# A change to a kernel

A Trainium2 kernel in raw Bass. Each change is traced through the code before it is run; then its result is given, and at the end why.

## The kernel

This version passes the check below. Parts that the changes do not touch are left out, as marked.

~~~python
from contextlib import ExitStack
import concourse.bass as bass
from concourse import mybir
F32 = mybir.dt.float32
F32R = mybir.dt.float32r
F16 = mybir.dt.float16
I32 = mybir.dt.int32
U32 = mybir.dt.uint32
# ... lines 9 to 15 stand in the diff
def plan(table_rows):
# ... lines 17 to 23 stand in the diff
        if n - 1 in onehot:
            continue
        if runs and runs[-1][-1] == n - 1 and len(runs[-1]) < MAX_ROUND:
# ... lines 27 to 33 stand in the diff
    pieces = []
    for m in range(nv - 1):
        pieces.append((triu(m, m + 1), min(half, nv - 1 - m), m // per_chunk, m % per_chunk * half, 1))
    for n in range(half):
        pieces.append((triu(n, nv - half + n), 1, (nv - 1) // per_chunk, (nv - 1) % per_chunk * half + n, 1))
        m = nv - half + n
        while m < nv - 1:
            cnt = min(nv - 1 - m, per_chunk - m % per_chunk)
            pieces.append((triu(n, m + 1), cnt, m // per_chunk, m % per_chunk * half + n + nv - m - 1, half - 1))
            m += cnt
    return pieces
def dlrm_tower(nc, r_dense, ids, tables, W1, b1, W2, b2, W3, out):
    B, NT = ids.shape
    D = r_dense.shape[1]
    F1, F2 = W1.shape[1], W2.shape[1]
    NV = NT + 1
    HALF = (NV - 1) // 2
    PAIRS = NV * HALF
    TILES = B // P
    UNITS = TILES // 2
    END = UNITS - 1
    Q = 2 * P
    NJ, NI = 4, P // 4
    F1C, F2C = F1 // P, F2 // P
    PC = -(-PAIRS // P)
# ... lines 59 to 70 stand in the diff
    dense_round = [r for r in range(NR) if 0 in rounds[r]][0]
    V = tables[onehot[0]].shape[0]
# ... lines 73 to 79 stand in the diff
    SHUFFLED = 16 * (PC + 1)
    WEIGHTS = 16 * (len(w1_pieces) + 5)
    dots = nc.dram_tensor("dots", (2, NV, NV, Q), F32, kind="Internal").ap()
    dots_last = nc.dram_tensor("dots_last", (2, NV, NV, P), F32, kind="Internal").ap()
    ids_rows = nc.dram_tensor("ids_rows", (UNITS, K, Q), F16, kind="Internal").ap()
    with ExitStack() as ctx:
        def sb(name, shape, dt):
            return ctx.enter_context(nc.sbuf_tensor(name, shape, dt))
        def psum(name, shape, dt):
            return ctx.enter_context(nc.psum_tensor(name, shape, dt))
        def sem(name):
            return ctx.enter_context(nc.semaphore(name))
        T = sb("T", [P, 3, P, NV], F32)
        tab_hi = sb("tab_hi", [P, K, CH, D], F32R)
        tab_lo = sb("tab_lo", [P, K, CH, D], F32R)
        hot = sb("hot", [P, 2, CH, Q], F32R)
        rows = sb("rows", [P, 2, len(flat), D], F32)
        gram = sb("gram", [P, 2, NV, Q // NJ], F32)
        pairs = sb("pairs", [P, 2, PC, Q], F32)
        dense = sb("dense", [P, 2, Q], F32)
        w1 = sb("w1", [P, PC + 1, F1], F32)
        w2 = sb("w2", [P, F1C, F2], F32)
        w3 = sb("w3", [P, F2], F32)
        bias1 = sb("bias1", [P, F1C], F32)
        bias2 = sb("bias2", [P, F2], F32)
# ... lines 105 to 115 stand in the diff
        def table_at(region, first):
            return region[:, first:first + CH * D].rearrange("p (c d) -> p c d", c=CH)
        gram_flat = gram[:].rearrange("p s n q -> p (s n q)")
# ... lines 119 to 126 stand in the diff
        steps = gram_ps[:, 1, 500:500 + CH]
        ids_first_landed = sem("ids_first_landed")
        ids_landed = sem("ids_landed")
# ... lines 130 to 136 stand in the diff
        shuffled = [sem(f"shuffled{i}") for i in range(2)]
        dots_last_stored = [sem(f"dots_last_stored{l}") for l in range(2)]
        shuffled_last = [[sem(f"shuffled_last{l}_{c}") for c in range(PC)] for l in range(2)]
        stored = sem("stored")
        ident_zero = sem("ident_zero")
# ... lines 142 to 147 stand in the diff
        ids_turned = sem("ids_turned")
        ids_t_ready = sem("ids_t_ready")
        ids_spread = sem("ids_spread")
        ids_relative = sem("ids_relative")
        hi_ready = sem("hi_ready")
        lo_ready = sem("lo_ready")
        hot_ready = sem("hot_ready")
        hot_looked = sem("hot_looked")
        turned = sem("turned")
        look_free = sem("look_free")
        dense_ready = sem("dense_ready")
        steps_ready = sem("steps_ready")
        gram_done = sem("gram_done")
        gram_free = sem("gram_free")
        l1_done = sem("l1_done")
        h1_ready = sem("h1_ready")
        l2_done = sem("l2_done")
        biased = sem("biased")
        y_ready = sem("y_ready")
        ids_v = ids.rearrange("(p t) f -> p t f", p=P)
        dense_v = r_dense.rearrange("(p t) d -> p t d", p=P)
        def second(u):
            return 1 + u % 2
        def T_tile(u, l):
            return T[:, l * second(u)]
# ... lines 173 to 189 stand in the diff
                        ("turn", u, 1, 2), ("look", u + 1, 2), ("turn", u, 1, 3), ("turn", u, 1, 4)]
            return [("turn", u, 1, 0), ("turn", u, 1, 1), ("look", u + 1, 0), ("turn", u, 1, 2), ("look", u + 1, 1),
                    ("turn", u, 1, 3), ("turn", u, 1, 4), ("look", u + 1, 2)]
        def second_half(u):
            if u > 0:
                return [("look", u + 1, g) for g in (3, 4, 5)] + [("turn", u + 1, 0, r) for r in range(NR)]
            return [("turn", u + 1, 0, 0), ("turn", u + 1, 0, 1), ("look", u + 1, 3), ("turn", u + 1, 0, 2),
                    ("turn", u + 1, 0, 3), ("look", u + 1, 4), ("turn", u + 1, 0, 4), ("look", u + 1, 5)]
        START = [("look", 0, 0), ("look", 0, 1), ("turn", 0, 0, 0), ("look", 0, 2), ("turn", 0, 0, 1),
                 ("look", 0, 3), ("turn", 0, 0, 2), ("look", 0, 4), ("turn", 0, 0, 3), ("turn", 0, 0, 4),
                 ("look", 0, 5)]
        order = list(START)
        for u in range(END):
# ... lines 203 to 209 stand in the diff
            return [mlp_ps[:, 1].rearrange("p f q -> p (f q)"), gram_ps[:, 0], gram_ps[:, 1],
                    mlp_ps[:, 0].rearrange("p f q -> p (f q)"), look_ps[:, 3]][j]
        def ids_bank(g):
            return [mlp_ps[:, 1].rearrange("p f q -> p (f q)"), gram_ps[:, 0], gram_ps[:, 1],
# ... lines 214 to 222 left out
        def dots_store(rows_dram, j, first, end):
            at = 64 * (j // 2) + NV * (j % 2)
            return (rows_dram.rearrange("m n (j i) -> m n j i", j=NJ)[:, :, j],
                    gram[at:at + NV, j % 2, :, first:end])
        def pairs_load(rows_dram, c, dst):
            samples, step = rows_dram.shape[2], NV + 1
            count = min(MC, NV - 1 - MC * c)
            src = rows_dram.rearrange("m n s -> (m n s)")[(MC * c * step + 1) * samples:
                                                          ((MC * c + count) * step + 1) * samples]
            src = src.rearrange("(m x) -> m x", m=count)[:, 0:HALF * samples]
            return dst[0:count * HALF], src.rearrange("m (k s) -> m k s", k=HALF)
        def far_load(rows_dram, dst):
            first, step = (NV - HALF) * NV, NV + 1
            return (dst[KP - HALF:KP],
                    rows_dram.rearrange("m n s -> (m n) s")[first:first + (HALF - 1) * step + 1:step])
# ... lines 238 to 240 left out
        def last_pairs(l, c):
            return pairs[0:KP, END % 2, c, l * P:(l + 1) * P]
        block = ctx.enter_context(nc.Block())
# ... lines 244 to 250 stand in the diff
                sp.dma_start(raw[k][VP16:VP], src[VP16:VP]).then_inc(raw_landed[k], 16)
            def load_dense(u, l):
                t = 2 * u + l
# ... lines 254 to 264 stand in the diff
                        sp.dma_start(w1[r:r + step * (cnt - 1) + 1:step, c, :], W1[w_row:w_row + cnt, :]
                                     ).then_inc(weights_landed, 16)
            def load_small_weights():
                sp.dma_start(w1[:, PC, :], W1[PAIRS:PAIRS + D, :]).then_inc(weights_landed, 16)
                with nc.allow_non_contiguous_dma(reason="a few hundred words"):
                    sp.dma_start(bias1[:], b1.rearrange("(c p) -> p c", p=P)).then_inc(weights_landed, 16)
                sp.dma_start(w3[:], W3.rearrange("f o -> o f").to_broadcast([P, F2])).then_inc(weights_landed, 16)
                sp.dma_start(bias2[:], b2.rearrange("(o f) -> o f", o=1).to_broadcast([P, F2])).then_inc(weights_landed, 16)
            def shuffle(u):
                if u >= 2:
                    sp.wait_ge(shuffled[u % 2], SHUFFLED * (u // 2))
                sp.wait_ge(gram_free, 2 * BLOCKS * (u + 1))
                for j in range(NJ):
                    sp.dma_start(*dots_store(dots[u % 2], j, 0, 2 * NI)).then_inc(dots_stored, 16)
                if u >= 2:
                    sp.wait_ge(l1_done, 2 * (u - 1))
                sp.wait_ge(dots_stored, STORED * (u + 1))
                for c in range(PC):
                    sp.dma_start(*pairs_load(dots[u % 2], c, pairs[0:KP, u % 2, c])).then_inc(shuffled[u % 2], 16)
                sp.dma_start(*far_load(dots[u % 2], pairs[0:KP, u % 2, PC - 1])).then_inc(shuffled[u % 2], 16)
            def shuffle_last(l, groups, chunks):
                sp.wait_ge(gram_free, BLOCKS * (2 * END + l + 1))
                for j in groups:
                    sp.dma_start(*dots_store(dots_last[l], j, l * NI, (l + 1) * NI)).then_inc(dots_last_stored[l], 16)
                if l == 0:
                    sp.wait_ge(l1_done, 2 * (END - 1))
                sp.wait_ge(dots_last_stored[l], STORED)
                for c in chunks:
                    sp.dma_start(*pairs_load(dots_last[l], c, last_pairs(l, c))).then_inc(shuffled_last[l][c], 16)
                if l == 0:
# ... lines 295 to 318 stand in the diff
                    sp.wait_ge(lo_ready, lo_count(WHOLE[1]))
# ... lines 320 to 325 stand in the diff
            sp.wait_ge(y_ready, 2 * UNITS)
            sp.dma_start(out.rearrange("(p t) o -> p (t o)", p=P), y[:]).then_inc(stored, 16)
            sp.wait_ge(stored, 16)
        @block.gpsimd
        def _(pool):
            nc.gpsimd.memset(ident[:], 0.0).then_inc(ident_zero, 1)
            pool.wait_ge(ident_zero, 1)
            nc.gpsimd.affine_select(out=ident[:], in_=ident[:], compare_op=ALU.not_equal, fill=1.0, base=0,
# ... lines 334 to 346 stand in the diff
                        looked(5), looked(6), (turned, NR * (t + 1) + 5), (l1_done, 2 * u),
                        *(dots[:2] + late[:2] + dots[2:] + late[2:] if u + 1 < END else dots + late),
                        (turned, NR * (t + 2) + 3), (turned, NR * (t + 2) + 5)]
            def keep_pace(t, i):
                if t == 0:
                    if i == 14:
                        pool.wait_ge(hot_looked, 2)
                elif t == 1:
                    if i in (1, 4, 8, 12, 14):
                        pool.wait_ge(hot_looked, {1: 2, 4: 4, 8: 6, 12: 8, 14: 9}[i])
                elif t == 2:
                    if i == 4:
                        pool.wait_ge(gram_done, 3)
                    elif i in (1, 8, 12, 15):
                        pool.wait_ge(hot_looked, {1: 10, 8: 12, 12: 14, 15: 16}[i])
                elif t == 3:
                    if i in (1, 12):
# ... lines 364 to 386 stand in the diff
                        pool.indirect_dma_start(
                            rows[:, t % 2, place[n], :], None, tables[n - 1],
                            bass.IndirectOffsetOnAxis(ap=index[:, n - 1:n].bitcast(U32), axis=0),
                        ).then_inc(rows_landed[t % 2][r], 16)
# ... lines 391 to 393 left out
        def _(dve):
            def split(k):
                dve.wait_ge(hi_ready, hi_count(k))
                if k in WHOLE:
                    dve.wait_ge(hot_looked, look_count(0, k))
                for c in range(0, CH, 2):
                    minus = nc.vector.tensor_tensor(tab_lo[:VP, k, c:c + 2], raw[k][:VP, c:c + 2],
# ... lines 401 to 425 stand in the diff
                    dve.wait_ge(l1_done, 2 * (u - 1))
                dve.wait_ge(look_free, use_of["turn", u, l, dense_round] + 1)
                if u == END:
                    dst = dense[:, u % 2, l * P:(l + 1) * P].rearrange("p (g s i) -> p g s i", g=2, s=2)
                else:
                    dst = dense[:, u % 2].rearrange("p (g s l i) -> p l g s i", g=2, s=2, l=2)[:, l]
                nc.vector.tensor_copy(dst, T_tile(u, l)[:, :, 0].rearrange("p (g i s) -> p g s i", g=2, s=2)
                                      ).then_inc(dense_ready, 1)
            def gram_out(u, l, parts=range(BLOCKS)):
                if u == 0 and l == 0:
                    dve.wait_ge(lo_ready, len(in_turn))
                if u > 0 and l == 0 and 0 in parts:
                    dve.wait_ge(dots_stored, STORED * u)
                for b in parts:
                    first, end = pieces(u, l)[b]
                    dve.wait_ge(gram_done, BLOCKS * (2 * u + l) + b + 1)
                    nc.vector.tensor_copy(gram[:, :, :, l * NI + first:l * NI + end],
                                          gram_ps[:, b % 2, 0:2 * (end - first) * NV]
                                          .rearrange("p (i s n) -> p s n i", s=2, n=NV)).then_inc(gram_free, 1)
            def y_out(u):
# ... lines 446 to 449 left out
                nc.vector.tensor_tensor(sums, sums, bias2[:].rearrange("p (l f) -> p l f", l=1).to_broadcast([P, 2, F2]),
# ... lines 451 to 455 left out
            def last_y_out(l):
                dve.wait_ge(l2_done, UNITS + l)
                if l == 0:
                    nc.vector.tensor_tensor(last_l2(l), last_l2(l), bias2[:], ALU.add).then_inc(biased, 1)
                    dve.wait_ge(biased, UNITS)
                nc.vector.scalar_tensor_tensor(last_l2(l), last_l2(l), 0.0, w3[:], ALU.max, ALU.mult,
                                               accum_out=y[:, 2 * END + l:2 * END + l + 1]).then_inc(y_ready, 1)
            nc.vector.memset(ids_hot[:, K * TILES:], 0.0).then_inc(ids_hot_ready, 1)
            nc.vector.memset(hot[:VP, 1, 0:2].bitcast(F32), 0.0).then_inc(zeros_ready, 1)
            dve.wait_ge(ident_ready, 1)
            nc.vector.tensor_copy(ident_half, ident[0:K, 0:K].rearrange("p (k o) -> p k o", o=1).to_broadcast([K, K, P])
                                  ).then_inc(ident_half_ready, 1)
            dve.wait_ge(ids_landed, 16)
# ... lines 469 to 475 stand in the diff
            split(looked_first[3])
            compare(0, 2)
            compare(0, 3)
            split(looked_first[5])
# ... lines 480 to 492 stand in the diff
            compare(1, 1)
            gram_out(0, 0, (2, 3))
            split(WHOLE[0])
            for at in range(2, 7):
                compare(1, at)
            dense_out(0, 1)
            gram_out(0, 1, (0, 1))
            compare(1, 7)
            gram_out(0, 1, (2, 3))
            split(WHOLE[1])
            compare(1, 8)
            split(WHOLE[2])
            compare(1, 9)
# ... lines 506 to 511 stand in the diff
                compare(u + 1, 3)
                gram_out(u, 0, (2, 3))
                compare(u + 1, 4)
                compare(u + 1, 5)
                compare(u + 1, 6)
                compare(u + 1, 7)
                dense_out(u, 1)
                if u + 1 < END:
                    gram_out(u, 1, (0, 1))
# ... lines 521 to 532 stand in the diff
            dense_out(END, 1)
            gram_out(END, 1)
            y_out(END - 1)
# ... lines 536 to 538 left out
        def _(act):
            def hi_out(k):
                act.wait_ge(raw_landed[k], 32)
# ... lines 542 to 557 stand in the diff
                if len(ks) == 1:
                    nc.scalar.copy(T_unit(u)[:, :, :, n0], src[:, 0:Q].rearrange("p (l q) -> p l q", l=2)
                                   ).then_inc(look_free, 1)
                else:
                    n1 = onehot[ks[1]] + 1
# ... lines 563 to 569 stand in the diff
                nc.scalar.copy(T_tile(u, l)[:, :, n:n + cnt].rearrange("p q n -> p n q"),
                               look_ps[:, bank_of(("turn", u, l, r)), 0:cnt * P].rearrange("p (n q) -> p n q", n=cnt)
                               ).then_inc(look_free, 1)
            def h1_out(u, half):
# ... lines 574 to 578 left out
                for f in l1_order(u)[half * F1C // 2:(half + 1) * F1C // 2]:
                    by_sample = h1[:, f].rearrange("p (l g i s) -> p g s l i", l=2, g=2, s=2)
                    by_pair = mlp_ps[:, f // 2, f % 2].rearrange("p (g s l i) -> p g s l i", g=2, s=2, l=2)
                    for g in range(2):
                        relu = nc.scalar.activation(by_sample[:, g], by_pair[:, g], ACT.Relu, bias=bias1[:, f:f + 1])
                    relu.then_inc(h1_ready, 1)
            def last_h1_out(l):
                for step in range(F1C if l else F1C // 2):
                    act.wait_ge(l1_done, 2 * END + 2 * l + step + 1)
                    for f in ([step] if l else [2 * step, 2 * step + 1]):
                        nc.scalar.activation(h1[:, f, l * P:(l + 1) * P].rearrange("p (g i s) -> p g s i", g=2, s=2),
                                             last_l1(l, f).rearrange("p (g s i) -> p g s i", g=2, s=2),
                                             ACT.Relu, bias=bias1[:, f:f + 1]).then_inc(h1_ready, 1)
# ... lines 592 to 597 left out
                for c in chunks:
                    act.dma_start(*pairs_load(dots_last[1], c, last_pairs(1, c))).then_inc(shuffled_last[1][c], 16)
                act.dma_start(*far_load(dots_last[1], last_pairs(1, PC - 1))).then_inc(shuffled_last[1][PC - 1], 16)
# ... lines 601 to 607 stand in the diff
            look_out(0, 0)
            for g in range(4):
                cnt = min(2, UNITS - 1 - 2 * g)
# ... lines 611 to 626 stand in the diff
            turn_out(0, 0, 3)
            turn_out(0, 0, 4)
            look_out(0, 5)
            turn_out(0, 1, 0)
            turn_out(0, 1, 1)
            look_out(1, 0)
            turn_out(0, 1, 2)
            look_out(1, 1)
# ... lines 635 to 641 stand in the diff
            turn_out(1, 0, 2)
            turn_out(1, 0, 3)
            look_out(1, 4)
            turn_out(1, 0, 4)
            look_out(1, 5)
            for u in range(1, END):
# ... lines 648 to 654 left out
                look_out(u + 1, 2)
                if u == 1:
                    h1_out(u - 1, 0)
# ... lines 658 to 665 stand in the diff
                    turn_out(u + 1, 0, r)
            turn_out(END, 1, 0)
            turn_out(END, 1, 1)
# ... lines 669 to 678 left out
        def _(pe):
            def take_bank(key):
                if use_of[key] >= RING:
                    pe.wait_ge(look_free, use_of[key] - RING + 1)
                return bank_of(key)
# ... lines 684 to 690 stand in the diff
                        pe.wait_ge(raw_landed[k], 32)
                        for c in range(CH):
                            mm = pe.matmul(dst, raw[k][:VP, c], hot[:VP, slot, c].bitcast(F32),
# ... lines 694 to 700 stand in the diff
                        for half, w in enumerate((tab_hi, tab_lo)):
                            mm = pe.matmul(dst, w[:VP, k, c], hot[:VP, slot, c],
                                           start=(c == 0 and half == 0), stop=(c == CH - 1 and half == 1))
                    mm.then_inc(hot_looked, 1)
# ... lines 705 to 713 stand in the diff
                t = 2 * u + l
                if b == 0:
                    pe.wait_ge(look_free, use_of["turn", u, l, NR - 1] + 1)
                    if l == 0:
                        pe.wait_ge(look_free, use_of["look", u, len(looks(u)) - 1] + 1)
# ... lines 719 to 727 stand in the diff
                    for g in range(2):
                        at = (i - first) * 2 * NV
                        mm = pe.matmul(gram_ps[64 * g:64 * g + 2 * NV, b % 2, at:at + 2 * NV], src[:, g, i],
                                       src[:, g, i], start=True, stop=True)
                mm.then_inc(gram_done, 1)
            def layer1(u, first, end):
                for i in range(first, end):
# ... lines 735 to 742 left out
                    if u > 0 and c == 0 and f == 2:
                        pe.wait_ge(h1_ready, F1C * u)
                    kk = P if c == PC else KP
                    rhs = dense[:, u % 2] if c == PC else pairs[:kk, u % 2, c]
                    mm = pe.matmul(mlp_ps[:, f * 2 // F1C, f % 2], w1[:kk, c, f * P:(f + 1) * P], rhs,
# ... lines 748 to 750 left out
            def layer2(u, tiles=range(2)):
                pe.wait_ge(h1_ready, F1C * (u + 1))
                for l in tiles:
                    for c in range(F1C):
                        mm = pe.matmul(mlp_ps[:, 0, l], h1[:, c, l * P:(l + 1) * P], w2[:, c],
                                       start=(c == 0), stop=(c == F1C - 1))
                if l == 1:
                    mm.then_inc(l2_done, 1)
            def last_layer1(l):
                def product(f, c, first):
                    if c == PC:
                        rhs, kk = dense[:, END % 2, l * P:(l + 1) * P], P
# ... lines 763 to 765 left out
                    return pe.matmul(last_l1(l, f), w1[:kk, c, f * P:(f + 1) * P], rhs,
                                     start=(c == first), stop=(c == PC - 1))
                pe.wait_ge(dense_ready, 2 * END + l + 1)
                if l == 0:
                    for f in range(F1C):
# ... lines 771 to 775 left out
                for f in range(F1C):
                    product(f, PC, PC)
                for c in range(PC):
                    for f in range(F1C):
# ... lines 780 to 782 left out
            def last_layer2(l):
                for c in range(F1C):
                    pe.wait_ge(h1_ready, F1C * (END + l) + c + 1)
                    mm = pe.matmul(last_l2(l), h1[:, c, l * P:(l + 1) * P], w2[:, c],
                                   start=(c == 0 and l == 0), stop=(c == F1C - 1))
                mm.then_inc(l2_done, 1)
            def idle_products(n, wide):
                zeros = hot[:VP, 1, 0:wide].rearrange("p c q -> p (c q)")
                for _ in range(n):
                    mm = pe.matmul(look_ps[:, 2, 0:wide * Q], hot[:VP, 1, 0, 0:P], zeros, start=True, stop=True)
                return mm
            def turn_ids(t, dst):
                return pe.transpose(dst, ids_hot[:, t * K:t * K + P], ident[:])
# ... lines 796 to 809 stand in the diff
                    mm.then_inc(ids_spread, 1)
# ... lines 811 to 817 stand in the diff
                if at == 3 or t == TILES - 1:
                    mm.then_inc(ids_turned, 1)
            look(0, 1)
# ... lines 821 to 829 left out
            pe.wait_ge(ids_t_ready, UNITS)
# ... lines 831 to 850 left out
            for u in range(1, END):
# ... lines 852 to 882 left out
                for r in range(3, NR):
# ... lines 884 to 900 left out
            pe.wait_ge(y_ready, 2 * (UNITS - 1))
# ... lines 902 to 906 left out
def kernel(**inputs):
# ... lines 908 to 913 left out
    for name in _INS:
        a = _np.ascontiguousarray(inputs[name])
        arrays[f"in_{name}_dram"] = a
        args.append(nc.dram_tensor(f"in_{name}_dram", a.shape, _mybir.dt.from_np(a.dtype), kind="ExternalInput").ap())
    out = nc.dram_tensor("out_0_dram", (inputs['r_dense'].shape[0], 1), _mybir.dt.float32, kind="ExternalOutput").ap()
# ... lines 919 to 921 left out
~~~

## The check

Each version is built for the chip and then run in the instruction-level simulator with its race detector on. The run must end, and the outputs must be finite and agree with the reference within bounds. A version can fail by a data race, a semaphore race, a deadlock, NaN or inf, wrong values, a read of memory that it has not written, or a refusal by the build. The simulator fills memory that was never written with NaN and refuses most reads of bytes that still belong to an earlier tile. The race detector takes semaphore waits and drains, with what follows from them, as order. Queue order serves between TensorE's matmuls and transposes, except in the row-tile case below; on another engine it does not order a compute instruction's write after an earlier compute instruction's read, whatever the distance. It also counts as data races, when nothing orders them, two engines on one PSUM bank and 32-partition quadrant, reads included; two matmuls from different row tiles of one tiling mode into one bank and quadrant; and two Pool instructions in which different Q7 cores both read or both write the same 16 partitions, the cores being counted from each operand's start partition. A wait on an engine's compute instruction covers its earlier compute instructions. Most reads of SBUF or PSUM bytes last written under another tensor's name are refused, padding included.

## Change 1, to the kernel above

~~~diff
--- before.py
+++ after.py
@@ -9,7 +9,7 @@
 ALU = mybir.AluOpType
 ACT = mybir.ActivationFunctionType
 P = 128
-ONEHOT = 10
+ONEHOT = 11
 RING = 4
 MAX_ROUND = 4
 BLOCKS = 4
@@ -17,7 +17,7 @@
     nt = len(table_rows)
     least = min(table_rows)
     small = [f for f in range(nt) if table_rows[f] == least]
-    first = ONEHOT - 7
+    first = ONEHOT - 8
     onehot = sorted(small[-7:] + small[:first])
     runs = []
     for n in range(nt + 1):
@@ -27,7 +27,9 @@
             runs[-1].append(n)
         else:
             runs.append([n])
-    return onehot, runs[1:] + runs[:1]
+    rounds = runs[1:] + runs[:1]
+    added = [f for f in small if f not in onehot and any(r[0] == f + 1 and len(r) > 1 for r in rounds)][-1]
+    return onehot + [added], rounds, [[n for n in r if n != added + 1] for r in rounds]
 def pair_weight_pieces(nv, half, per_chunk):
     def triu(n, m):
         return n * nv - n * (n + 1) // 2 + m - n - 1
@@ -59,12 +61,19 @@
     MC = NV // PC
     KP = MC * HALF
     K = ONEHOT
-    LOOKS_FIRST = ((1, 0), (3, 2), (5, 4), (6, 7), (8,), (9,))
-    LOOKS = ((0, 2), (4, 6), (7, 8), (9, 1), (3,), (5,))
-    WHOLE = (1, 3, 5)
-    LEADING = (0, 1, 2, 3, 4, 6, 5, 7, 8, 9)
+    LOOKS_FIRST = ((7, 0), (8, 1), (9, 2), (3, 4), (5,), (6,))
+    LOOKS_SECOND = ((0, 1), (2, 3), (4, 5), (6, 7), (8,), (9,))
+    LOOKS = ((0, 1), (2, 3), (4, 5), (6, 7), (8, 9), (10,))
+    FEW = 10
+    ADDED = 2
+    WHOLE = (7, 8, 9)
+    LATE = 10
+    LEADING = (0, 7, 1, 8, 2, 3, 9, 4, 5, 6, 10)
+    BATCH = 3
+    BATCHES = 3
     IDS_PLACE = 7
-    onehot, rounds = plan([t.shape[0] for t in tables])
+    onehot, rounds_more, rounds_less = plan([t.shape[0] for t in tables])
+    rounds = rounds_more
     NR = len(rounds)
     flat = [n for r in rounds for n in r]
     place = {n: i for i, n in enumerate(flat)}
@@ -73,7 +82,7 @@
     CH = 8
     VP = V // CH
     VP16 = VP // 16 * 16
-    assert VP * CH == V and VP <= P and V <= 2048 and D == P and F1C == 4 and F2C == 2 and K % 2 == 0
+    assert VP * CH == V and VP <= P and V <= 2048 and D == P and F1C == 4 and F2C == 2 and K == FEW + 1
     assert NV % 2 == 1 and MC * PC == NV and KP <= P and 18 * NV <= 500 and dense_round == NR - 1
     w1_pieces = pair_weight_pieces(NV, HALF, MC)
     STORED = 16 * NJ
@@ -105,11 +114,12 @@
         h1 = sb("h1", [P, F1C, Q], F32)
         y = sb("y", [P, TILES], F32)
         ids_all = sb("ids_all", [P, TILES, NT], I32)
-        ids_first = sb("ids_first", [P, NT], I32)
-        ids_near = sb("ids_near", [P, 2, K, Q], F16)
+        ids_near = sb("ids_near", [P, BATCHES * BATCH, Q], F16)
+        numbers = sb("numbers", [P, CH], F32)
         ident = sb("ident", [P, P], F32)
         minus_row = sb("minus_row", [P, 1], F32)
         spare = T[:, 2].rearrange("p q n -> p (q n)")
+        ids_first = spare[:, P * NV - NT:].bitcast(I32)
         ids_hot = spare[:, 2 * CH * D:2 * CH * D + K * (TILES - 1) + P]
         ident_half = spare[0:K, 5 * CH * D // 2:5 * CH * D // 2 + P * K // 2].bitcast(F16).rearrange("p (k o) -> p k o", k=K)
         ids_t = rows[:, 1, IDS_PLACE:].rearrange("p n d -> p (n d)").bitcast(F16)[0:K, 0:B]
@@ -119,8 +129,10 @@
         raw_slots = [table_at(spare, i * CH * D) for i in range(2)] + [table_at(gram_flat, i * CH * D) for i in range(3)]
         whole_raw = [table_at(w1[:].rearrange("p c f -> p (c f)"), 0), table_at(pairs[:].rearrange("p a c q -> p (a c q)"), 0),
                      table_at(h1[:].rearrange("p f q -> p (f q)"), 0)]
-        in_turn = [k for k in range(K) if k not in WHOLE]
-        raw = [whole_raw[WHOLE.index(k)] if k in WHOLE else raw_slots[in_turn.index(k) % len(raw_slots)] for k in range(K)]
+        in_turn = [k for k in range(FEW) if k not in WHOLE]
+        raw = [whole_raw[WHOLE.index(k)] if k in WHOLE else raw_slots[in_turn.index(k) % len(raw_slots)] for k in range(FEW)]
+        raw += [table_at(w2[:].rearrange("p c f -> p (c f)"), 0)]
+        ids_near_end = dense[:].rearrange("p a q -> p (a q)").bitcast(F16)[:, 0:2 * Q].rearrange("p (k q) -> p k q", k=2)
         look_ps = psum("look_ps", [P, RING, 512], F32)
         gram_ps = psum("gram_ps", [P, 2, 512], F32)
         mlp_ps = psum("mlp_ps", [P, 2, 2, Q], F32)
@@ -130,7 +142,7 @@
         dense_landed = [sem(f"dense_landed{l}") for l in range(2)]
         rows_landed = [[sem(f"rows_landed{l}_{r}") for r in range(NR)] for l in range(2)]
         ids_rows_stored = sem("ids_rows_stored")
-        ids_near_landed = [sem(f"ids_near_landed{i}") for i in range(2)]
+        ids_near_landed = [sem(f"ids_near_landed{i}") for i in range(BATCHES)]
         raw_landed = [sem(f"raw_landed{k}") for k in range(K)]
         weights_landed = sem("weights_landed")
         dots_stored = sem("dots_stored")
@@ -142,6 +154,7 @@
         ident_ready = sem("ident_ready")
         ident_half_ready = sem("ident_half_ready")
         minus_row_ready = sem("minus_row_ready")
+        numbers_ready = sem("numbers_ready")
         zeros_ready = sem("zeros_ready")
         zeros_used = sem("zeros_used")
         ids_hot_ready = sem("ids_hot_ready")
@@ -173,17 +186,31 @@
         def T_unit(u):
             return T[:, 0:second(u) + 1:second(u)]
         def looks(u):
-            return LOOKS if u else LOOKS_FIRST
+            return (LOOKS_FIRST, LOOKS_SECOND)[u] if u < ADDED else LOOKS
+        def rounds_of(u):
+            return rounds_more if u < ADDED else rounds_less
+        def rows_count(u, r):
+            return 16 * sum(len(rounds_of(v)[r]) - (r == dense_round) for v in range(u + 1))
+        def hands_before(u):
+            return FEW * u if u <= ADDED else FEW * ADDED + K * (u - ADDED)
         def by_steps(u, at):
             return u >= 3 and at not in (3, 9)
         looked_first = [k for g in LOOKS_FIRST for k in g]
-        looked = [k for g in LOOKS for k in g]
+        def in_order(u):
+            return [k for g in looks(u) for k in g]
         def look_count(u, k):
-            return K * u + (looked if u else looked_first).index(k) + 1
+            return hands_before(u) + in_order(u).index(k) + 1
+        def by_table(ks):
+            return sorted(ks, key=lambda k: onehot[k])
+        def ids_used(b):
+            if b < BATCHES:
+                return max(look_count(0, k) for k in range(BATCH * b, min(BATCH * (b + 1), FEW - 2)))
+            u, at = (BATCH * (b - BATCHES + 1) - 1) // K + 1, (BATCH * (b - BATCHES + 1) - 1) % K
+            return min(hands_before(u) + at + 1, hands_before(u + 1))
         def hi_count(k):
             return LEADING.index(k) + 1
         def lo_count(k):
-            return looked.index(k) + 1
+            return k + 1
         def first_half(u):
             if u > 0:
                 return [("turn", u, 1, 0), ("look", u + 1, 0), ("look", u + 1, 1), ("turn", u, 1, 1),
@@ -203,7 +230,7 @@
             order += first_half(u) + second_half(u)
         order += [("turn", END, 1, r) for r in range(NR)]
         use_of = {key: i for i, key in enumerate(order)}
-        assert NR == 5 and K == 10 and len(use_of) == len(order) == UNITS * (len(LOOKS) + 2 * NR)
+        assert NR == 5 and len(use_of) == len(order) == UNITS * (len(LOOKS) + 2 * NR)
         def bank_of(key):
             return use_of[key] % RING
         def spread_bank(j):
@@ -244,7 +271,7 @@
         @block.sync
         def _(sp):
             def load_raw(k):
-                if k not in WHOLE and in_turn.index(k) >= len(raw_slots):
+                if k in in_turn and in_turn.index(k) >= len(raw_slots):
                     sp.wait_ge(lo_ready, in_turn.index(k) - len(raw_slots) + 1)
                 src = tables[onehot[k]].rearrange("(p c) d -> p c d", c=CH)
                 sp.dma_start(raw[k][0:VP16], src[0:VP16]).then_inc(raw_landed[k], 16)
@@ -254,11 +281,13 @@
                 if u > 0:
                     sp.wait_ge(turned, NR * (t - 1))
                 sp.dma_start(rows[:, l, place[0], :], dense_v[:, t, :]).then_inc(dense_landed[l], 16)
-            def load_ids_near(u):
-                if u >= 2:
-                    sp.wait_ge(hot_ready, K * (u - 1))
-                sp.dma_start(ids_near[:, u % 2], ids_rows[u:u + 1].rearrange("u k q -> u (k q)")
-                             .to_broadcast([P, K * Q])).then_inc(ids_near_landed[u % 2], 16)
+            def load_ids_near(b):
+                first, end = K + BATCH * b, min(K + BATCH * (b + 1), K * UNITS)
+                place = b % BATCHES * BATCH
+                sp.wait_ge(hot_ready, ids_used(b))
+                sp.dma_start(ids_near[:, place:place + end - first], ids_rows.rearrange("u k q -> (u k q)")[first * Q:end * Q]
+                             .rearrange("(o x) -> o x", o=1).to_broadcast([P, (end - first) * Q])
+                             ).then_inc(ids_near_landed[b % BATCHES], 16)
             def load_pair_weights(c):
                 for w_row, cnt, chunk, r, step in w1_pieces:
                     if chunk == c:
@@ -295,24 +324,32 @@
                     sp.dma_start(*far_load(dots_last[l], last_pairs(l, PC - 1))).then_inc(shuffled_last[l][PC - 1], 16)
             sp.dma_start(ids_first[:], ids_v[:, 0, :]).then_inc(ids_first_landed, 16)
             sp.dma_start(ids_all[:], ids_v).then_inc(ids_landed, 16)
-            for k in range(8):
+            for k in (0, 7, 1, 8, 2, 9, 3, 4):
                 load_raw(k)
             load_dense(0, 0)
-            load_raw(8)
+            load_raw(5)
             sp.wait_ge(ids_t_ready, UNITS)
             sp.dma_start(ids_rows.rearrange("u k q -> k u q"), ids_t.rearrange("k (u q) -> k u q", u=UNITS)
                          ).then_inc(ids_rows_stored, 16)
-            load_raw(9)
+            load_raw(6)
+            load_dense(0, 1)
+            load_raw(LATE)
             sp.wait_ge(ids_rows_stored, 16)
+            load_ids_near(0)
+            load_small_weights()
             load_ids_near(1)
-            load_dense(0, 1)
-            load_small_weights()
+            load_ids_near(2)
             load_pair_weights(2)
+            batch, batches = 3, -(-K * END // BATCH)
             for u in range(END):
                 load_dense(u + 1, 0)
-                if u + 2 < UNITS:
-                    load_ids_near(u + 2)
+                while batch < batches and BATCH * (batch - 2) <= K * u + 2:
+                    load_ids_near(batch)
+                    batch += 1
                 load_dense(u + 1, 1)
+                while batch < batches and BATCH * (batch - 2) <= K * u + 7:
+                    load_ids_near(batch)
+                    batch += 1
                 if u == 0:
                     sp.wait_ge(lo_ready, lo_count(WHOLE[0]))
                     load_pair_weights(0)
@@ -320,6 +357,7 @@
                 shuffle(u)
                 if u == 0:
                     load_pair_weights(1)
+                    sp.wait_ge(lo_ready, lo_count(LATE))
                     sp.dma_start(w2[:], W2.rearrange("(c p) f -> p c f", p=P)).then_inc(weights_landed, 16)
             shuffle_last(0, range(NJ), range(PC))
             shuffle_last(1, range(NJ // 2), range(0, PC, 2))
@@ -334,13 +372,15 @@
                                     pattern=[[-1, P]], channel_multiplier=1).then_inc(ident_ready, 1)
             nc.gpsimd.iota(minus_row[:], pattern=[[0, 1]], base=0, channel_multiplier=-CH,
                            allow_small_or_imprecise_dtypes=True).then_inc(minus_row_ready, 1)
-            STEP_OF = (4, 5, 6, 6, 8, 8, 8, 10, 10, 11, 12, 12, 13, 13, 15, 16, 16, 17, 18, 19, 20, 21, 21, 22, 23, 23, 24, 25, 26, 26, 27, 28)
+            nc.gpsimd.iota(numbers[:], pattern=[[1, CH]], base=0, channel_multiplier=CH,
+                           allow_small_or_imprecise_dtypes=True).then_inc(numbers_ready, 1)
+            STEP_OF = (4, 5, 6, 6, 8, 8, 8, 10, 10, 11, 12, 12, 13, 15, 16, 16, 17, 18, 19, 20, 21, 21, 22, 23, 24, 25, 26, 27, 28, 29)
             def progress(u):
                 def looked(table):
-                    return hot_looked, K * (u + 1) + table
+                    return hot_looked, hands_before(u + 1) + table
                 t = 2 * u
                 dots = [(gram_done, BLOCKS * (t + 1) + b + 1) for b in range(BLOCKS)]
-                late = [looked(7), looked(8), looked(9), looked(10)]
+                late = [looked(7), looked(8), looked(9), looked(10), looked(11)]
                 return [(gram_done, BLOCKS * t + 1), (gram_done, BLOCKS * t + 2), looked(1), looked(2),
                         (gram_done, BLOCKS * t + 3), (gram_done, BLOCKS * t + 4), looked(3), looked(4),
                         (turned, NR * (t + 1) + 2), (l1_done, 2 * u - 1), (turned, NR * (t + 1) + 3),
@@ -364,23 +404,23 @@
                         pool.wait_ge(gram_done, 6 if i == 1 else 10)
                     elif i in (4, 8, 15):
                         pool.wait_ge(hot_looked, {4: 17, 8: 19, 15: 22}[i])
-                elif i not in (0, 3, 7, 11, 14):
+                elif i not in (0, 3, 7, 11, 13):
                     u = t // 2 - 1
                     steps_u = progress(u) + (progress(u + 1) if u + 1 < END else [])
-                    pool.wait_ge(*steps_u[min(STEP_OF[16 * (t % 2) + i], len(steps_u) - 1)])
+                    pool.wait_ge(*steps_u[min(STEP_OF[15 * (t % 2) + i], len(steps_u) - 1)])
             def gather(t):
                 if t == 0:
                     pool.wait_ge(ids_first_landed, 16)
                 if t == 1:
                     pool.wait_ge(ids_landed, 16)
                 index = ids_first if t == 0 else ids_all[:, t]
-                gathered = [n for r in rounds for n in r if n]
+                gathered = [n for r in rounds_of(t // 2) for n in r if n]
                 for r in range(NR):
                     if t >= 2:
                         pool.wait_ge(turned, NR * (t - 2) + r + 1)
                     if t == 1 and r == 2:
                         pool.wait_ge(ids_rows_stored, 16)
-                    for n in rounds[r]:
+                    for n in rounds_of(t // 2)[r]:
                         if n == 0:
                             continue
                         keep_pace(t, gathered.index(n))
@@ -401,25 +441,27 @@
                                                     tab_hi[:VP, k, c:c + 2].bitcast(F32), ALU.subtract)
                 minus.then_inc(lo_ready, 1)
             def compare(u, at):
-                k = (looked if u else looked_first)[at]
+                k = in_order(u)[at]
+                count = hands_before(u) + at
                 if u == 0:
                     dve.wait_ge(ids_relative, k // 2 * 2 + 2)
+                    near = ids_near[:VP, k] if k < FEW - 2 else ids_near_end[:VP, k - FEW + 2]
                 else:
-                    dve.wait_ge(ids_relative, K * (u + 1))
-                if K * u + at >= 2:
-                    dve.wait_ge(hot_looked, K * u + at - 1)
+                    b, place = (K * (u - 1) + at) // BATCH, (K * (u - 1) + at) % (BATCH * BATCHES)
+                    dve.wait_ge(ids_near_landed[b % BATCHES], 16 * (b // BATCHES + 1))
+                    near = ids_near[:VP, place]
+                if count >= 2:
+                    dve.wait_ge(hot_looked, count - 1)
                 elif at == 1:
                     dve.wait_ge(zeros_used, 1)
                 if by_steps(u, at):
-                    if u == 3 and at == 0:
-                        dve.wait_ge(steps_ready, CH)
-                    near = ids_near[:VP, u % 2, k:k + 1].to_broadcast([VP, CH, Q])
-                    eq = nc.vector.tensor_tensor(hot[:VP, at % 2], near, steps[:VP].rearrange(
+                    near = ids_near[:VP, place:place + 1].to_broadcast([VP, CH, Q])
+                    eq = nc.vector.tensor_tensor(hot[:VP, count % 2], near, steps[:VP].rearrange(
                         "p (c q) -> p c q", q=1).to_broadcast([VP, CH, Q]), ALU.is_equal)
                 else:
                     for c in range(CH):
-                        eq = nc.vector.tensor_scalar(hot[:VP, at % 2, c], ids_near[:VP, u % 2, k], float(c), None,
-                                                     ALU.is_equal)
+                        number = numbers[:VP, c:c + 1] if u else float(c)
+                        eq = nc.vector.tensor_scalar(hot[:VP, count % 2, c], near, number, None, ALU.is_equal)
                 eq.then_inc(hot_ready, 1)
             def dense_out(u, l):
                 if u >= 2:
@@ -469,7 +511,8 @@
             ids_hot_v = ids_hot[:, 0:K * TILES].rearrange("p (t k) -> p t k", k=K)
             nc.vector.tensor_copy(ids_hot_v[:, :, 0:1], ids_all[:, :, onehot[0]:onehot[0] + 1]).then_inc(ids_hot_ready, 1)
             nc.vector.tensor_copy(ids_hot_v[:, :, 1:3], ids_all[:, :, onehot[1]:onehot[2] + 1]).then_inc(ids_hot_ready, 1)
-            nc.vector.tensor_copy(ids_hot_v[:, :, 3:], ids_all[:, :, onehot[3]:onehot[-1] + 1]).then_inc(ids_hot_ready, 1)
+            nc.vector.tensor_copy(ids_hot_v[:, :, 3:FEW], ids_all[:, :, onehot[3]:onehot[FEW - 1] + 1]).then_inc(ids_hot_ready, 1)
+            nc.vector.tensor_copy(ids_hot_v[:, :, FEW:], ids_all[:, :, onehot[LATE]:onehot[LATE] + 1]).then_inc(ids_hot_ready, 1)
             compare(0, 0)
             split(looked_first[1])
             compare(0, 1)
@@ -480,13 +523,13 @@
             compare(0, 4)
             split(looked_first[6])
             compare(0, 5)
-            for at in range(6, K):
+            for at in range(6, FEW):
                 if at > 6:
                     split(looked_first[at])
                 compare(0, at)
             dve.wait_ge(ids_t_ready, UNITS)
-            for c in range(CH):
-                nc.vector.memset(steps[:, c:c + 1], float(c)).then_inc(steps_ready, 1)
+            dve.wait_ge(numbers_ready, 1)
+            nc.vector.tensor_copy(steps, numbers[:]).then_inc(steps_ready, 1)
             compare(1, 0)
             dense_out(0, 0)
             gram_out(0, 0, (0, 1))
@@ -506,6 +549,7 @@
             compare(2, 0)
             dense_out(1, 0)
             compare(2, 1)
+            split(LATE)
             for u in range(1, END):
                 gram_out(u, 0, (0, 1))
                 compare(u + 1, 2)
@@ -521,12 +565,14 @@
                     compare(u + 1, 8)
                     compare(u + 1, 9)
                     gram_out(u, 1, (2, 3))
+                    compare(u + 1, 10)
                     compare(u + 2, 0)
                     compare(u + 2, 1)
                 else:
                     gram_out(u, 1)
                     compare(u + 1, 8)
                     compare(u + 1, 9)
+                    compare(u + 1, 10)
                 dense_out(u + 1, 0)
                 y_out(u - 1)
             gram_out(END, 0)
@@ -542,16 +588,13 @@
                 nc.scalar.copy(tab_hi[:VP, k], raw[k][:VP]).then_inc(hi_ready, 1)
             def spread_out(j):
                 act.wait_ge(ids_spread, j + 1)
-                nc.scalar.activation(ids_near[:VP, 0, 2 * j:2 * j + 2], spread_bank(j)[:VP].rearrange(
+                near = ids_near[:VP, 2 * j:2 * j + 2] if 2 * j < FEW - 2 else ids_near_end[:VP]
+                nc.scalar.activation(near, spread_bank(j)[:VP].rearrange(
                     "p (k q) -> p k q", k=2), ACT.Identity, bias=minus_row[:VP]).then_inc(ids_relative, 2)
-            def make_relative(u):
-                act.wait_ge(ids_near_landed[u % 2], 16 * ((u + 1) // 2))
-                nc.scalar.activation(ids_near[:VP, u % 2], ids_near[:VP, u % 2], ACT.Identity,
-                                     bias=minus_row[:VP]).then_inc(ids_relative, K)
             def look_out(u, g):
                 if g == 0 and u > 0:
                     act.wait_ge(gram_done, BLOCKS * (2 * u - 1))
-                ks = sorted(looks(u)[g])
+                ks = by_table(looks(u)[g])
                 act.wait_ge(hot_looked, max(look_count(u, k) for k in ks))
                 n0 = onehot[ks[0]] + 1
                 src = look_ps[:, bank_of(("look", u, g))]
@@ -563,7 +606,7 @@
                     nc.scalar.copy(T_unit(u)[:, :, :, n0:n1 + 1:n1 - n0].rearrange("p l q n -> p n l q"),
                                    src.rearrange("p (n l q) -> p n l q", n=2, l=2)).then_inc(look_free, 1)
             def turn_out(u, l, r):
-                n, cnt = rounds[r][0], len(rounds[r])
+                n, cnt = rounds_of(u)[r][0], len(rounds_of(u)[r])
                 act.wait_ge(turned, NR * (2 * u + l) + r + 1)
                 if r == dense_round and u > 0:
                     act.wait_ge(dense_ready, 2 * u - 1 + l)
@@ -601,7 +644,7 @@
             act.wait_ge(ids_turned, 1)
             nc.scalar.copy(ids_t[:, 0:Q], mlp_ps[0:K, 0, 0]).then_inc(ids_t_ready, 1)
             act.wait_ge(minus_row_ready, 1)
-            for j in range(K // 2):
+            for j in range(FEW // 2):
                 spread_out(j)
             for k in LEADING[:5]:
                 hi_out(k)
@@ -611,16 +654,15 @@
                 act.wait_ge(ids_turned, g + 2)
                 nc.scalar.copy(ids_t[:, (2 * g + 1) * Q:(2 * g + 1 + cnt) * Q], ids_bank(g)[0:K, 0:cnt * Q]
                                ).then_inc(ids_t_ready, cnt)
-            hi_out(6)
+            hi_out(3)
             look_out(0, 1)
             turn_out(0, 0, 0)
+            hi_out(9)
+            hi_out(4)
             hi_out(5)
-            hi_out(7)
-            hi_out(8)
             look_out(0, 2)
             turn_out(0, 0, 1)
-            hi_out(9)
-            make_relative(1)
+            hi_out(6)
             look_out(0, 3)
             turn_out(0, 0, 2)
             look_out(0, 4)
@@ -635,7 +677,7 @@
             turn_out(0, 1, 3)
             turn_out(0, 1, 4)
             look_out(1, 2)
-            make_relative(2)
+            hi_out(LATE)
             turn_out(1, 0, 0)
             turn_out(1, 0, 1)
             look_out(1, 3)
@@ -658,8 +700,6 @@
                 turn_out(u, 1, 3)
                 turn_out(u, 1, 4)
                 h1_out(u - 1, 1)
-                if u + 2 < UNITS:
-                    make_relative(u + 2)
                 for g in (3, 4, 5):
                     look_out(u + 1, g)
                 for r in range(NR):
@@ -684,7 +724,7 @@
             def look(u, g, tables=slice(None)):
                 bank = take_bank(("look", u, g))
                 for k in looks(u)[g][tables]:
-                    at, slot = sorted(looks(u)[g]).index(k), (look_count(u, k) - 1) % 2
+                    at, slot = by_table(looks(u)[g]).index(k), (look_count(u, k) - 1) % 2
                     dst = look_ps[:, bank, at * Q:(at + 1) * Q]
                     pe.wait_ge(hot_ready, look_count(u, k))
                     if u == 0 and k in WHOLE:
@@ -694,7 +734,7 @@
                                            start=(c == 0), stop=(c == CH - 1))
                         mm.then_inc(hot_looked, 1)
                         continue
-                    if u <= 1:
+                    if u <= 1 or u == ADDED and k == LATE:
                         pe.wait_ge(hi_ready, hi_count(k))
                         pe.wait_ge(lo_ready, lo_count(k))
                     for c in range(CH):
@@ -705,9 +745,9 @@
             def turn(u, l, r):
                 if r == dense_round:
                     pe.wait_ge(dense_landed[l], 16 * (u + 1))
-                pe.wait_ge(rows_landed[l][r], 16 * (len(rounds[r]) - (r == dense_round)) * (u + 1))
+                pe.wait_ge(rows_landed[l][r], rows_count(u, r))
                 bank = take_bank(("turn", u, l, r))
-                for i, n in enumerate(rounds[r]):
+                for i, n in enumerate(rounds_of(u)[r]):
                     mm = pe.transpose(look_ps[:, bank, i * P:(i + 1) * P], rows[:, l, place[n], :], ident[:])
                 mm.then_inc(turned, 1)
             def products(u, l, b):
@@ -719,9 +759,9 @@
                 if BLOCKS * t + b >= 2:
                     pe.wait_ge(gram_free, BLOCKS * t + b - 1)
                 if t == 0 and b == 0:
-                    pe.wait_ge(steps_ready, CH)
+                    pe.wait_ge(steps_ready, 1)
                 if b % 2 == 1 and 1 < u < END:
-                    pe.wait_ge(hot_ready, K * (u + 1) + (2 if l == 0 else 8) + (b == 3 and (l == 0 or u + 1 < END)))
+                    pe.wait_ge(hot_ready, hands_before(u + 1) + (2 if l == 0 else 8) + (b == 3 and (l == 0 or u + 1 < END)))
                 src = T_tile(u, l).rearrange("p (g i s) n -> p g i (s n)", g=2, s=2)
                 first, end = pieces(u, l)[b]
                 for i in range(first, end):
@@ -796,14 +836,14 @@
             pe.wait_ge(zeros_ready, 1)
             idle_products(6, 2)
             pe.wait_ge(ident_ready, 1)
-            pe.wait_ge(ids_hot_ready, 4)
+            pe.wait_ge(ids_hot_ready, 5)
             for t in range(2):
                 mm = turn_ids(t, mlp_ps[:, 0, 0, t * P:(t + 1) * P])
             mm.then_inc(ids_turned, 1)
             idle_products(2, 2)
             pe.wait_ge(ident_half_ready, 1)
             pe.wait_ge(ids_t_ready, 1)
-            for k in range(K):
+            for k in range(FEW):
                 mm = pe.matmul(spread_bank(k // 2)[:, k % 2 * Q:(k % 2 + 1) * Q], ident_half[:, k], ids_t[:, 0:Q],
                                start=True, stop=True)
                 if k % 2 == 1:
@@ -811,7 +851,7 @@
             idle_products(1, 2)
             idle_products(2, 1).then_inc(zeros_used, 1)
             look(0, 0)
-            pe.wait_ge(ids_relative, K)
+            pe.wait_ge(ids_relative, FEW)
             for t in range(2, TILES):
                 g, at = (t // 2 - 1) // 2, (t - 2) % 4
                 mm = turn_ids(t, ids_bank(g)[:, at * P:(at + 1) * P])
~~~

### Trace

1. The diff, hunk by hunk.
- Constants and `plan`: ONEHOT 11; a table `added` becomes one-hot from unit 2 on; `rounds_more` and `rounds_less`.
- Look tables: LOOKS_FIRST, LOOKS_SECOND, LOOKS, FEW, WHOLE (7,8,9), LATE 10, LEADING, BATCH.
- SBUF: `ids_near` shrinks to 9 slots, `numbers` is new, `ids_first` moves into `spare`, `raw[10]` lies in w2, `ids_near_end` lies in dense.
- Semaphores: three `ids_near_landed`, plus `numbers_ready`.
- Helpers: counts, `ids_used`, `hi_count`, `lo_count`; the order assert.
- SP: loads reordered, `load_ids_near` by batch, w2 load waits for LATE.
- Pool: `numbers` iota, STEP_OF, gathers by `rounds_of`.
- DVE: `compare` on `count % 2`, `steps` copied from `numbers`, `split(LATE)`, `compare(u + 1, 10)`.
- ACT: `make_relative` removed, `hi_out` reordered.
- PE: counts by `hands_before` and `rounds_count`-style sums, `ids_hot_ready` 5.

2. Sizes. `18 * NV <= 500`, odd NV and MC*PC=NV with 16 gathers plus dense plus 10 one-hot columns give NV=27, HALF=13, PAIRS=351, PC=3. F1=512, F2=256. In `for g in range(4): cnt = min(2, UNITS - 1 - 2 * g)`, g=3 needs UNITS at least 8, so B is at least 2048. With UNITS=8, TILES=16.

3. Does SBUF still fit? Bytes per partition: T 41472, tab_hi 45056, tab_lo 45056, hot 16384, rows 17408, gram 13824, pairs 6144, dense 2048, w1 8192, w2 4096, w3 1024, bias1 16, bias2 1024, h1 4096, y 64, ids_all 1664, ids_near 4608, numbers 32, ident 512, minus_row 4. The sum is 212724. The Trainium skill's SBUF page gives 224 less 16 KiB, about 212992. 268 bytes remain, so it fits narrowly, unless padding or builder constants exceed that.

4. Overlays in `spare` (3456 words): raw slots 0..2047, ids_hot 2048..2340, ident_half 2560..3263, ids_first 3430..3455. They are disjoint. `look_out(1, 0)` later overwrites T[:, 2], and ACT has by then passed `turn_out(0, 0, 4)`. Those turns waited for tile 0's gathers through `rows_landed`, so the index reads are complete. This closes.

5. Does `ids_near_end` (dense[:, 0]) survive long enough? `dense_out(0, 0)` writes there after `compare(1, 0)`, which waits `hot_looked` 9. Tables 8 and 9 are hands 3 and 5 of unit 0. The wait covers their reads.

6. hi and lo counts. DVE splits 0,1,2,3,4,5,6, then 7,8,9, then 10, which matches `lo_count(k) = k + 1`. ACT issues hi for 0,7,1,8,2,3,9,4,5,6,10, equal to LEADING. w1 is reloaded behind lo 8, pairs behind lo 9 and w2 behind lo 11. `split(10)` itself waits hi 11, so both readers of `raw[10]` are finished.

7. Batches. `compare(1, 0)` uses batch 0 place 0, `compare(2, 0)` has index 11, batch 3, place 2. Batch 3 starts at flat row 20, so its third row is 22, unit 2 table 0. `ids_used(3)` is 13, the compare of unit 1 at 2, which last reads slot 2. `ids_used(0)`=6, (1)=9, (2)=10 cover unit 0. Within SP's u=0 trip, batches 3 and 4 are issued (3<=7, 6<=7) before the wait for lo 11. `split(LATE)` needs `compare(2, 1)`, index 12, batch 4, so no cycle appears there.

8. Hot slots: `count % 2` equals `(look_count - 1) % 2` on PE, and the `hot_looked` wait of `count - 1` frees the slot of two hands before. K odd does no harm. The last unit's eleventh hand has count 85.

9. Next, the moved SP line `load_dense(0, 1)`. Before, the order was the store of `ids_rows`, `load_raw(9)`, `sp.wait_ge(ids_rows_stored, 16)`, `load_ids_near(1)`, `load_dense(0, 1)`. Now it is the store, `load_raw(6)`, `load_dense(0, 1)`, `load_raw(LATE)`, and only then `sp.wait_ge(ids_rows_stored, 16)`. What does the store read? `ids_t = rows[:, 1, IDS_PLACE:]...bitcast(F16)[0:K, 0:B]`. 2048 halves are 1024 words, eight 128-word slots from slot 7: slots 7 to 14, on partitions 0..10.

10. Which slot does the dense load write? `rows[:, l, place[0], :]` with l=1. `dense_round == NR - 1`, and 0 heads that round, so place[0] is the number of entries in the first four rounds. The passing code skips pacing at `i not in (0, 3, 7, 11, 14)`. Read as the starts of the five rounds among 16 gathers, this gives 3, 4, 4, 3 and 2 gathers. It agrees with IDS_PLACE = 7 and with the wait at r == 2 of tile 1. The new list (0, 3, 7, 11, 13) fits the loss of one entry in round 3. The flat list is still built from `rounds_more`, so place[0] = 14. The table sizes are not shown, so this placement is an inference from these agreeing constants.

11. Do the bytes overlap? Slot 14 of rows[:, 1] holds ids_t halves 1792..2047, the ids of unit 7. The store reads all units of ids_t. The dense load writes all 128 partitions of slot 14. Overlap on partitions 0..10 is complete, and a larger B still includes the slot.

12. Does anything order them? `load_dense` waits only `if u > 0`. `load_raw(6)` waits `lo_ready` 2, which says nothing about the store. `ids_t_ready` orders ACT's writes before both DMAs, not the store's read before the load's write. Both DMAs are on SP. The Trainium skill's DMA page says that completion is not FIFO per issuing engine, and that nothing orders DMAs across the 16 engines; the order available is the completion semaphore. That wait now comes after the load. Pool still has its guard (`if t == 1 and r == 2: pool.wait_ge(ids_rows_stored, 16)`), but SP has lost its own.

13. Remaining places. `rows_count` sums each unit's gathers, with the dense member removed in the dense round, matching 16 per gather. `turn` and `turn_out` both use `rounds_of(u)`, and a round without its first entry stays consecutive. `numbers` is iota CH*p + c and the unit≥1 ids are raw, so equality matches row `p*CH + c`. DVE first reads it after `numbers_ready`. Six look groups per unit keep the assert.

14. Weighing. The counts, batch rotation and overlays close. The fault is the dense load of tile 1 into slot 14 while the store of ids_t may still read it. No semaphore separates them on any schedule. If the read loses, unit 7's ids would be wrong, but the race should be reported first. The remaining doubt is the inferred place[0] and the thin SBUF margin. The forecast is a data race between two DMAs on `rows`.

Verdict before the run: it fails with a data race (chance of passing: 10 in 100).

### Result

The version failed with a data race.

~~~text
RaceCondition: Single-core race (core 0)
WRITE(rows) without proper synchronization with prior op READ(rows) that updates ids_rows_stored to 16, but this WRITE only waited on ids_rows_stored >= 0. Both are SDMA packets (numbered per (queue, engine) ring, over the whole run, in the order their producers registered them): prior is packets on HWDGE queue of SP (qSPDynamicHW) engines 0,1,2,3,4,5,6,7,8,9,10 (#21 on engine 0); current is packets on HWDGE queue of SP (qSPDynamicHW) engines 0,1,2,3,4,5,6,7,8,9,10,11,12,13,14,15 (#24 on engine 0): the two DMAs spray these bytes over their engines differently (or the simulator does not know wh [cut]
Prior Instruction I-75 :  SP DMACopy wait:S[ids_t_ready]>=8 out=[dt.float16@ids_rows_set:[[256, 11], [2816, 8], [1, 256]]] in=[dt.float16@rows_set+6144:[[8704, 11], [256, 8], [1, 256]]] queue=qSPDynamicHW mode=Copy oob_is_err=True cce_op=AluOpType.bypass single_packet=False ant_dge_precooked=True  update:S[ids_rows_stored]+=16
Current Instruction I-79 :  SP DMACopy out=[dt.float32@rows_set+3968:[[4352, 128], [1, 128]]] in=[dt.float32@in_r_dense_dram_set+128:[[2048, 128], [1, 128]]] queue=qSPDynamicHW mode=Copy oob_is_err=True cce_op=AluOpType.bypass single_packet=False ant_dge_precooked=True  update:S[dense_landed1]+=16
~~~

## Trying a fix

Step 12 of the trace found this fault. I-75 is the ids_rows store, reading rows words 3072 to 4095; I-79 is load_dense(0, 1), writing words 3968 to 4095. The moved load requires only ids_rows_stored >= 0; it must follow the wait for 16.

~~~diff
--- before.py
+++ after.py
@@ -333,7 +333,7 @@
                          ).then_inc(ids_rows_stored, 16)
             load_raw(6)
-            load_dense(0, 1)
             load_raw(LATE)
             sp.wait_ge(ids_rows_stored, 16)
+            load_dense(0, 1)
             load_ids_near(0)
             load_small_weights()
~~~

The full count of 16 shows that the store has finished reading before slot 14 is overwritten. The store depends only on ids_t_ready, so the wait adds no cycle, and the load still precedes load_ids_near(0), which waits for hot_ready. No count or space total changes. The first fault may have hidden a later one in the batches, the Pool pacing or left-out PE lines, though the printed counts close. Chance of passing: 77 in 100.

The patched version passed the check.

The run confirms that the race on `rows` is gone and that no other fault showed; it was simulated, not run on a chip. The patch cures the fault. It gives up the overlap of tile 1's dense load with the store, and puts that load behind `load_raw(LATE)`. The forecast's "The store depends only on ids_t_ready" is too narrow: SP first passes `load_raw(5)`, which waits for `lo_ready` 1. No cycle follows.

## Why change 1 failed

The deciding rule is in the Trainium skill's DMA page: nothing orders DMAs across the 16 engines, and the completion semaphore gives the order. Within one ring a later write does follow an earlier read, but these two DMAs spread over different sets of engines. Before the change, `sp.wait_ge(ids_rows_stored, 16)` stood ahead of the load. A chip could be harmed too: dense data could be stored in place of the ids of unit 7 (not run).

The trace in hindsight. Step 12 decided it, on the overlap of steps 9 to 11. The run confirms place[0] = 14, which step 10 inferred from `IDS_PLACE` and the pacing list.

One slip: step 1 says "`rounds_count`-style sums"; the function is `rows_count`. The recount upholds 212724 bytes, `lo_ready` 2 for `load_raw(6)`, and batches 3 and 4 issued in SP's u=0 trip.

The first result settles the SBUF doubt of step 3, since the program was built and run. The patched version keeps the batches, counts and overlays that steps 4 to 8 closed, and it passes the check with them.

To carry over. When DMA issues are reordered around a completion wait, list each DMA that moves ahead of it and compare the bytes it reads and writes, overlays included, with those that the awaited DMA reads and writes; only two reads of the same bytes need no order. A shared issuing queue does not order them when they spread over the DMA engines differently, and within one ring it orders only a later write after an earlier read.
